# Two-layer image block: dynamic convolution, then local attention with depthwise branch

A Trainium2 kernel in Tile, and a series of changes to it. Each change is traced through the code, then its result is given.

The kernel takes images of 256 channels by 64 x 64 in eight bands of eight rows, and its main loop runs `for g in range(-AHEAD, B * NB)` with eight steps per band. The first layer (small maps, hidden maps, tap weights, group norm) works about a dozen bands ahead of the second layer (attention over 14 x 14 key windows, a depthwise branch and its dynamic weight). TensorE writes PSUM tiles of the tags `gen`, `small`, `sco` and `acc`; ScalarE and VectorE empty them, GpSimd combines results in SBUF, and DRAM tiles carry bands between layouts. `after(n, f)` defers a closure until `advance()` has been called n more times, which fixes the code order under `tc.manual_schedule()`. Tile derives the waits from the tile accesses, and each tag's `bufs` bounds how many of its tiles live at once.

## The inputs

The reference program's inputs, by name, type and shape:

~~~text
x: float32 [8, 256, 64, 64]
L0_conv_w1: float32 [32, 256]
L0_conv_b1: float32 [32]
L0_conv_w2: float32 [32, 256]
L0_conv_b2: float32 [32]
L0_conv_w3: float32 [256, 256]
L0_conv_b3: float32 [256]
L0_conv_bn1_g: float32 [320]
L0_conv_bn1_b: float32 [320]
L0_conv_bn1_m: float32 [320]
L0_conv_bn1_v: float32 [320]
L0_conv_cw1: float32 [32, 320]
L0_conv_bn2_g: float32 [32]
L0_conv_bn2_b: float32 [32]
L0_conv_bn2_m: float32 [32]
L0_conv_bn2_v: float32 [32]
L0_conv_cw2: float32 [288, 32]
L0_conv_cb2: float32 [288]
L1_conv_Wq: float32 [256, 256]
L1_conv_bq: float32 [256]
L1_conv_Wk: float32 [256, 256]
L1_conv_bk: float32 [256]
L1_conv_Wv: float32 [256, 256]
L1_conv_bv: float32 [256]
L1_conv_Wp: float32 [64, 2]
L1_conv_bp: float32 [64]
L1_conv_Wfc: float32 [2304, 256]
L1_conv_w1: float32 [256, 1, 3, 3]
L1_conv_w2: float32 [256, 1, 3, 3]
L1_conv_rate1: float32 []
L1_conv_rate2: float32 []
~~~

## The kernel

This version passes the check below. Parts that the changes do not touch are left out, as marked.

~~~python
from contextlib import ExitStack
import numpy as np
import concourse.bass as bass
import concourse.tile as tile
from concourse import mybir
from concourse.masks import make_identity
from concourse._compat import with_exitstack
F32 = mybir.dt.float32
BF16 = mybir.dt.bfloat16
AF = mybir.ActivationFunctionType
ALU = mybir.AluOpType
AX = mybir.AxisListType
PSUM = bass.MemoryType.PSUM
DRAM = bass.MemoryType.DRAM
P = 128
C = 256
NCT = C // P
H = W = 64
HW = H * W
R = 8
BAND = R * W
NB = H // R
GN_EPS = 1e-5
BN_EPS = 1e-5
REL = 32
KK = 9
NQR = P // REL
SR = R // NQR
SHARE = C // REL
PIECE = SR * W
RUN = (SR - 1) * (W + 2) + W
TG = 2, 3
HP = W + 2
HR = R + 2
HEADS = 4
HD = C // HEADS
KA = 7
PAD = KA // 2
WP = W + 2 * PAD
TQ = 8
NT = W // TQ
NQ = TQ * TQ
RP = R + 2 * PAD
KW = TQ + 2 * PAD
NKEY = KW * KW
CHUNK = R * KW
NPROB = 2 * CHUNK
NEG = -1.0e30
TABLES = "natural_log_exp_and_others"
AHEAD = NB + 4
AHEAD0 = AHEAD + NB + 1
STEPS = NCT * NT // 2
TAPS_AT = (1, 2, 3, 4, 5), (0, 2, 4)
PRODUCTS_AT = ((1, 2),) * 5, ((7, 14, 10), (9, 17, 13), (12, 20, 16))
CB3, CBQ, CBK, CBP, CWP0, CWP1, CW1, CW2, CBV = 0, 1, 2, 3, 4, 5, 6, 15, 24
NCHAN = 25
PG, PB, PM, PV, PB21, PG2, PB2, PM2, PV2, PCB2 = 0, 3, 6, 9, 12, 13, 14, 15, 16, 17
NPAR = 26
RLOC, RR1, RR2 = 0, WP, WP + 1
NROW = WP + 2
def taps(first, last, i, j):
    r0, r1 = max(first, 1 - i), min(last, H + 1 - i)
    return r0, r1, max(0, 1 - j), min(W, W + 1 - j)
@with_exitstack
def conv_layers_kernel(ctx: ExitStack, tc: tile.TileContext, ins: dict, out: bass.AP):
    nc = tc.nc
    x_in = ins["x"]
    B = x_in.shape[0]
    const = ctx.enter_context(tc.tile_pool(name="const", bufs=1))
    def x_tile(use, b, i):
        bufs = {"xs": 1, "xc": 2, "xr": 2}[use]
        return w0.tile([P, NCT, BAND], F32, tag=use, name=f"{use}_{b}_{i}", bufs=bufs)
    def load_x(b, i, use, t=None):
        t = x_tile(use, b, i) if t is None else t
        nc.sync.dma_start(
            out=t, in_=x_in[b].rearrange("(t p) n -> p t n", p=P)[:, :, i * BAND : (i + 1) * BAND]
        )
        return t
    late = []
    def load(name, shape, src=None, now=True):
        t = const.tile(shape, F32, name=f"c_{name}")
        late.append(lambda: nc.scalar.dma_start(out=t, in_=ins[name] if src is None else src))
        if now:
            late.pop()()
        return t
    nc.scalar.preload_act_table_set(TABLES)
    gmat = load("gmat", [P, P])
    par = load("par", [P, NPAR])
    chan = load("chan", [P, NCT, NCHAN], ins["chan"].rearrange("(t p) n -> p t n", p=P))
    rowp = load("rowp", [P, NROW], ins["rowp"].partition_broadcast(P))
    w12 = load("w12", [P, NCT, 2 * REL], ins["w12"].rearrange("(t p) n -> p t n", p=P))
    w3 = load("w3", [P, NCT, C], ins["w3"].rearrange("(t p) n -> p t n", p=P))
    c1 = load("c1", [P, 3, REL])
    gq = load("gq", [P, P])
    gc = load("gc", [P, NCT, P])
    c2 = load("c2", [P, KK, P], now=False)
    wq = load("wq", [P, NCT, C], ins["wq"].rearrange("(t p) n -> p t n", p=P), now=False)
    wk = load("wk", [P, NCT, C], ins["wk"].rearrange("(t p) n -> p t n", p=P), now=False)
    wv = load("wv", [P, NCT, C], ins["wv"].rearrange("(t p) n -> p t n", p=P), now=False)
    wfc_in = ins["wfc"].rearrange("(t p) k n -> p t k n", p=P)
    wfc = load("wfc", [P, NCT, KK - 1, C], wfc_in[:, :, : KK - 1], now=False)
    ident = const.tile([P, P], F32, name="ident")
    make_identity(nc, ident)
    mask = load("mask", [P, NKEY], now=False)
    probs = [const.tile([P, 2, NPROB], F32, name=f"prob_{i}") for i in range(3)]
    x3n = [const.tile([P, R, HP], F32, name=f"x3n_{ct}") for ct in range(NCT)]
    h2n = [const.tile([P, SR, HP], F32, name=f"h2n_{i}") for i in range(2)]
    for t in probs + x3n + h2n:
        nc.gpsimd.memset(t, 0.0)
    def inverse_root(v):
        nc.scalar.activation(v, v, AF.Ln)
        nc.scalar.activation(v, v, AF.Exp, scale=-0.5)
    def rstd_(out_, var, eps):
        nc.vector.tensor_scalar(out_, var, eps, None, ALU.add)
        inverse_root(out_)
    bn1s = const.tile([P, 3], F32, name="bn1s")
    bn1b = const.tile([P, 3], F32, name="bn1b")
    bn2s = const.tile([P, 1], F32, name="bn2s")
    bn2b = const.tile([P, 1], F32, name="bn2b")
    for s, t, g, b_, m, v, n, p in (
        (bn1s, bn1b, PG, PB, PM, PV, 3, P),
        (bn2s, bn2b, PG2, PB2, PM2, PV2, 1, P),
    ):
        rstd_(s, par[:p, v : v + n], BN_EPS)
# ... lines 125 to 127 left out
    bq = const.tile([P, NCT], F32, name="bq")
# ... lines 129 to 131 left out
    bv = const.tile([P, NCT], F32, name="bv")
# ... lines 133 to 135 left out
    pecol = const.tile([P, W], F32, name="pecol")
    perow = const.tile([P, WP], F32, name="perow")
# ... lines 138 to 141 left out
    stat = ctx.enter_context(tc.tile_pool(name="stat", bufs=2))
    w0 = ctx.enter_context(tc.tile_pool(name="l0", bufs=2))
    w1 = ctx.enter_context(tc.tile_pool(name="l1", bufs=2))
    ps = ctx.enter_context(tc.tile_pool(name="ps", bufs=1, space=PSUM))
    dram = ctx.enter_context(tc.tile_pool(name="dram", bufs=3 * NB, space=DRAM))
    def layer1_loads():
        last = w1.tile([P, NCT, 1, C], F32, tag="oc", name="last")
        for f in late:
            f()
        nc.scalar.dma_start(out=last, in_=wfc_in[:, :, KK - 1 :])
        def first():
            nc.vector.tensor_scalar(wv, wv, rate1, None, ALU.mult)
        def difference(kt):
            nc.vector.tensor_sub(wfc[:, kt], wfc[:, kt], last[:, kt].to_broadcast([P, KK - 1, C]))
        return [first, lambda: difference(0), lambda: difference(1)]
    class Image:
        def __init__(self):
            self.x2, self.x3, self.x3q, self.xg, self.xc, self.x1 = {}, {}, {}, {}, {}, {}
            self.yp, self.vc, self.vd, self.vt, self.xr, self.pe = {}, {}, {}, {}, {}, {}
            self.qb, self.kb, self.hid, self.sums = {}, {}, {}, {}
    images = [Image() for b in range(B)]
    place, later = [0], []
    def after(n, f):
        later.append((place[0] + n, f))
    def advance():
        place[0] += 1
        ready = [f for p, f in later if p <= place[0]]
        later[:] = [d for d in later if d[0] > place[0]]
        for f in ready:
            f()
    def gn_affine(sts, means, name, done):
        n = len(sts)
        mv = stat.tile([P, n, 2], F32, name=f"mv_{name}", tag=f"mv{n}")
        for ct, st in enumerate(sts):
            nc.vector.bn_aggr(mv[:, ct, :], st)
        mean, var = mv[:, :, 0], mv[:, :, 1]
        gm, d, sc, bi = (stat.tile([P, n], F32, name=f"{v}_{name}", tag=f"{v}{n}") for v in ("gm", "d", "sc", "bi"))
        def group_means(v, k):
            pg = ps.tile([P, n], F32, name=f"pg_{name}_{k}", tag="gen", bufs=4)
            nc.tensor.matmul(pg, means, v, start=True, stop=True)
            return pg
        def a1():
            pg = group_means(mean, 0)
            after(2, lambda: a2(pg))
        def a2(pg):
            nc.vector.tensor_copy(gm, pg)
            for ct in range(n):
                c = slice(ct, ct + 1)
                nc.vector.tensor_scalar(d[:, c], pg[:, c], mean[:, c], None, ALU.subtract)
                nc.vector.tensor_scalar(d[:, c], d[:, c], d[:, c], var[:, c], ALU.mult, ALU.add)
            after(5, a3)
        def a3():
            pg = group_means(d, 1)
            after(2, lambda: a4(pg))
        def a4(pg):
            nc.vector.tensor_scalar(sc, pg, GN_EPS, None, ALU.add)
            after(2, a5)
        def a5():
            inverse_root(sc)
            after(4, a6)
        def a6():
            for ct in range(n):
                c = slice(ct, ct + 1)
                nc.vector.tensor_scalar(bi[:, c], gm[:, c], sc[:, c], -1.0, ALU.mult, ALU.mult)
            done(sc, bi)
        after(3, a1)
    def first_stats(b, i, use="xs", t=None, n=9):
        im = images[b]
        if i == 0:
            im.st0 = stat.tile([P, NCT, NB, 6], F32, tag="st", name=f"st0_{b}")
        x = load_x(b, i, use, t)
        def take():
            for ct in range(NCT):
                nc.vector.bn_stats(im.st0[:, ct, i, :], x[:, ct, :])
        after(n, take)
        return x
    def scaled_weights(b):
        im = images[b]
        def scale(sc, bi):
            im.w12s = w0.tile([P, NCT, 2 * REL], F32, tag="w12s", name=f"w12s_{b}", bufs=1)
            im.w3s = w0.tile([P, NCT, C], F32, tag="w3s", name=f"w3s_{b}", bufs=1)
            for kt in range(NCT):
                nc.scalar.activation(im.w12s[:, kt], w12[:, kt], AF.Copy, scale=sc[:, kt : kt + 1])
                nc.scalar.activation(im.w3s[:, kt], w3[:, kt], AF.Copy, scale=sc[:, kt : kt + 1])
            after(5, lambda: through(bi))
        def through(bi):
            pb = ps.tile([P, 1 + NCT], F32, tag="gen", name=f"pb_{b}", bufs=4)
            for m, to, w in ((0, 0, w12), (0, 64, w12), (1, 0, w3[:, :, :P]), (2, 0, w3[:, :, P:])):
                for kt in range(NCT):
                    nc.tensor.matmul(
                        pb[to : to + w.shape[2], m : m + 1], w[:, kt], bi[:, kt : kt + 1],
                        start=(kt == 0), stop=(kt == NCT - 1),
                    )
            after(2, lambda: biases(pb))
        def biases(pb):
            im.bias = w0.tile([P, 1 + NCT], F32, tag="bias", name=f"bias_{b}")
            nc.vector.tensor_add(im.bias[:, 0:1], pb[:, 0:1], par[:, PB21 : PB21 + 1])
            for ct in range(NCT):
                nc.vector.tensor_add(
                    im.bias[:, 1 + ct : 2 + ct], pb[:, 1 + ct : 2 + ct], chan[:, ct, CB3 : CB3 + 1]
                )
        gn_affine([im.st0[:, ct] for ct in range(NCT)], gmat, f"a{b}", scale)
    def small_maps(b, i, home):
        im = images[b]
        p12 = home[:, 2 * P :].rearrange("p (r c) -> p r c", r=R // 2)
        for kt in range(NCT):
            for u in range(2):
                nc.tensor.matmul(
                    p12[64 * u : 64 * u + 64], im.w12s[:, kt, :],
                    im.xc[i][:, kt, u * BAND // 2 : (u + 1) * BAND // 2],
                    start=(kt == 0), stop=(kt == NCT - 1),
                )
        im.x2[i] = w0.tile([P, HR, W], F32, tag="x2", name=f"x2_{b}_{i}", bufs=2)
        return lambda u: write_maps(b, i, p12, u)
# ... lines 256 to 280 left out
    def value_maps(b, i, mt, alone):
        im = images[b]
        if mt == 0:
            im.x3[i] = dram.tile([C, R, HP], F32, tag="x3", name=f"x3_{b}_{i}")
        p3 = ps.tile([P, BAND], F32, tag="gen", name=f"p3_{b}_{i}_{mt}", bufs=4)
# ... lines 286 to 294 left out
    def pieces(v, q):
        return v.rearrange("(g s) n -> g s n", s=SHARE)[:, :, q * PIECE : (q + 1) * PIECE]
    def values_by_group(b, i):
        im = images[b]
        t = im.x3q[i] = w0.tile([P, SHARE, SR + 2, HP], F32, tag="x3q", name=f"x3q_{b}_{i}", bufs=2)
        x3 = {j: im.x3[j].rearrange("(g s) r c -> g s r c", s=SHARE) for j in range(max(i - 1, 0), min(i + 2, NB))}
        for q in range(NQR):
# ... lines 302 to 306 left out
            elif q == 0:
                nc.sync.dma_start(out=d[:, :, 0], in_=x3[i - 1][:, :, R - 1])
            if q == NQR - 1 and i == NB - 1:
                nc.gpsimd.memset(d[:, :, SR + 1], 0.0)
            elif q == NQR - 1:
                nc.sync.dma_start(out=d[:, :, SR + 1], in_=x3[i + 1][:, :, 0])
    def x_by_group(b, i, alone):
        tag, pool = ("ex", w1) if alone else ("xg", w0)
        t = pool.tile([P, SHARE, SR, W], F32, tag=tag, name=f"xg_{b}_{i}", bufs=3 if alone else 2)
        images[b].xg[i] = t
        nc.sync.dma_start(out=t.rearrange("p s r c -> p (s r c)"), in_=ins["xg"][b, i])
    def hidden_maps(b, i, alone):
        im = images[b]
        hids = []
        h2 = h2n[i % 2][:, :, :W]
        def hidden(t):
            n = P if t == 0 else 96
            hid = w0.tile([P, R, W], F32, tag="hid", name=f"hid_{b}_{i}_{t}", bufs=2)
            nc.scalar.activation(
                hid[:n], im.x2[i][:n, t : t + R, :], AF.Relu, bias=bn1b[:n, t : t + 1], scale=bn1s[:n, t : t + 1]
            )
            hids.append(hid)
        def conv(home, first, last, start, stop):
            ph = home[:, 2 * P : 3 * P].rearrange("p (r c) -> p r c", r=SR)
            for t in range(first, last):
                n = P if t == 0 else 96
                for q in range(NQR):
                    nc.tensor.matmul(
                        ph[q * REL : (q + 1) * REL], c1[:n, t], hids[t][:n, q * SR : (q + 1) * SR],
                        start=(t == start), stop=(t == stop),
                    )
            return ph
        def relu(v):
            nc.scalar.activation(h2, v, AF.Relu, bias=bn2b, scale=bn2s)
        def one(home):
            ph = conv(home, 0, 2, 0, 1)
            after(1, lambda: hidden(2))
            after(2, lambda: nc.scalar.copy(h2, ph))
        def two(home):
            ph = conv(home, 2, 3, 2, 2)
            after(1, lambda: nc.vector.tensor_add(h2, ph, h2))
            after(3, lambda: relu(h2))
        hidden(0)
        after(3 if alone else 5, lambda: hidden(1))
        if alone:
            home = ps.tile([P, 4 * P], F32, tag="acc", name=f"ph_{b}_{i}")
            after(7, lambda: conv(home, 0, 2, 0, 2))
            after(8, lambda: hidden(2))
            after(12, lambda: after(4, lambda ph=conv(home, 2, 3, 0, 2): relu(ph)))
        return [two, one]
    def tap_weights(b, i, u, alone, at):
        im = images[b]
        first, n = TG[alone] * u, min(TG[alone], KK - TG[alone] * u)
        pw = ps.tile([P, n, SR * HP], F32, tag="gen", name=f"pw_{b}_{i}_{u}", bufs=4)
        for j in range(n):
            nc.tensor.matmul(
                pw[:, j], c2[:, first + j], h2n[i % 2].rearrange("p r c -> p (r c)"), start=True, stop=True
            )
        def product(j):
            k = first + j
            if alone and j == n - 1:
                prod = w1.tile([P, NCT, RP, W], F32, tag="yp", name=f"prod_{b}_{i}_{k}", bufs=3)
                prod = prod.rearrange("p t r c -> p (t r c)")[:, : SHARE * SR * HP]
                prod = prod.rearrange("p (s n) -> p s n", s=SHARE)
            else:
                prod = w0.tile([P, SHARE, SR * HP], F32, tag="prod", name=f"prod_{b}_{i}_{k}", bufs=2)
            at = k // 3 * HP + k % 3
            nc.vector.scalar_tensor_tensor(
                prod[:, :, :RUN], pw[:, j, :RUN].unsqueeze(1).to_broadcast([P, SHARE, RUN]),
                par[:, PCB2 + k : PCB2 + k + 1],
                im.x3q[i].rearrange("p s r c -> p s (r c)")[:, :, at : at + RUN], ALU.add, ALU.mult,
            )
            if alone and j == n - 1:
                after(9, lambda: gather(prod))
            else:
                nc.gpsimd.tensor_add(im.xg[i], im.xg[i], rows(prod))
            if k == KK - 2 + (not alone):
                if alone:
                    after(13, combine)
                after(14 if alone else 7, take)
        def rows(v):
            return v.rearrange("p s (r c) -> p s r c", c=HP)[..., :W]
        def gather(prod):
            if u == 0:
                im.part = score_tile(f"sum_{b}_{i}").rearrange("p t (s r c) -> p t s r c", r=SR, c=W)
            for t in range(2):
                nc.tensor.matmul(
                    im.part[:, t], ident, rows(prod)[:, t * SHARE // 2 : (t + 1) * SHARE // 2],
                    start=(u == 0), stop=(u == KK // n - 1),
                )
        def combine():
            x = im.xg[i].rearrange("p s r c -> p (s r c)")
            nc.vector.tensor_add(x, im.part.rearrange("p t s r c -> p (t s r c)"), x)
        def take():
            x = im.xg[i]
            if i == 0:
                im.st1 = stat.tile([P, 2 * NB, 6], F32, tag="st1", name=f"st1_{b}")
            for t in range(2):
                v = x[:, t * SHARE // 2 : (t + 1) * SHARE // 2].rearrange("p s r c -> p (s r c)")
                nc.vector.bn_stats(im.st1[:, 2 * i + t, :], v)
            im.x1[i] = dram.tile([C, BAND], F32, tag="x1", name=f"x1_{b}_{i}")
            if alone:
                after(9, lambda: keep(nc.scalar))
            else:
                keep(nc.sync)
        def keep(queue):
            for q in range(NQR):
                v = im.xg[i][q * REL : (q + 1) * REL].rearrange("p s r c -> p s (r c)")
                queue.dma_start(out=pieces(im.x1[i], q), in_=v)
        for j in range(n):
            after(at[j], lambda j=j: product(j))
    def norm_rows(b):
        im = images[b]
        def keep(sc, bi):
            both = stat.tile([P, 2], F32, name=f"both_{b}", tag="both")
            nc.vector.tensor_copy(both[:, 0:1], sc)
            nc.vector.tensor_copy(both[:, 1:2], bi)
            after(3, lambda: by_channel(both))
        def by_channel(both):
            pg = ps.tile([P, NCT, 2], F32, tag="gen", name=f"pgc_{b}", bufs=4)
            for ct in range(NCT):
                nc.tensor.matmul(pg[:, ct], gc[:, ct], both, start=True, stop=True)
            after(2, lambda: take(pg))
        def take(pg):
            im.aff = stat.tile([P, NCT, 2], F32, name=f"aff_{b}", tag="aff")
            nc.vector.tensor_copy(im.aff, pg)
        gn_affine([im.st1], gq, f"b{b}", keep)
    def load_rows(b, i):
        im = images[b]
        yp = im.yp[i] = w1.tile([P, NCT, RP, W], F32, tag="yp", name=f"yp_{b}_{i}", bufs=3)
        x1 = {j: im.x1[j].rearrange("(t p) (r c) -> p t r c", p=P, r=R) for j in range(max(i - 1, 0), min(i + 2, NB))}
        for ct in range(NCT):
            nc.sync.dma_start(out=yp[:, ct, PAD : PAD + R], in_=x1[i][:, ct])
            if i:
                nc.sync.dma_start(out=yp[:, ct, :PAD], in_=x1[i - 1][:, ct, R - PAD :])
            if i < NB - 1:
                nc.sync.dma_start(out=yp[:, ct, PAD + R :], in_=x1[i + 1][:, ct, :PAD])
    def normalise(b, i, ct):
        im = images[b]
        v = im.yp[i][:, ct, PAD if i == 0 else 0 : PAD + R if i == NB - 1 else RP]
        nc.scalar.activation(v, v, AF.Identity, bias=im.aff[:, ct, 1:2], scale=im.aff[:, ct, 0:1])
    def strided(v, at, *dims):
        return bass.AP(v.tensor, v.offset + at, [v.ap[0], *dims])
    def value_rows(j):
        first, last = (PAD, R + 1) if j == 0 else (0, R) if j < NB else (R - 1, R + PAD)
        return first, last, first if j < NB else 0
    def values(b, j, half):
        im = images[b]
        if half == 0:
            tag, bufs = ("ex", 3) if (b, j) == (0, 1) else ("vc", 1)
            im.vc[j] = w1.tile([P, R // 2, C], F32, tag=tag, name=f"vc_{b}_{j}", bufs=bufs)
        vc, yp = im.vc[j], im.yp[min(j, NB - 1)]
        first, last, _ = value_rows(j)
        pv = ps.tile([P, 2, C], F32, tag="gen", name=f"pv_{b}_{j}_{half}", bufs=4)
# ... lines 461 to 470 left out
        def take():
            nc.scalar.copy(vc[:, 2 * half : 2 * half + n], pv[:, :n])
        return take
    def store_values(b, j):
        im = images[b]
        vc = im.vc[j]
        vd = im.vd[j] = dram.tile([R + 1, WP, C], F32, tag="v", name=f"vd_{b}_{j}")
# ... lines 478 to 486 left out
    def mirror_rows(b, j):
        vd = images[b].vd[j]
        for d in range(1, PAD + 1):
            to, at = (PAD - d, PAD + d) if j == 0 else (PAD + d, PAD - d)
            nc.sync.dma_start(out=vd[to], in_=vd[at])
    def value_tile(b, j, u):
        im = images[b]
        vd = im.vd[j]
        vt = im.vt[j, u] = w1.tile([CHUNK, 2, C], F32, tag="vt", name=f"vt_{b}_{j}_{u}", bufs=11)
        at, n = (0, R) if j < NB else (1, 2 * PAD)
        for g in range(2):
            c0 = (2 * u + g) * TQ
            nc.sync.dma_start(out=vt[: n * KW, g], in_=vd[at : at + n, c0 : c0 + KW])
    def new_keys(i):
        return 2 * PAD if i else PAD, PAD + R if i == NB - 1 else KW
    def position(b, i):
        first, last = new_keys(i)
        n, a = last - first, i * R + first
        pe = images[b].pe[i] = w1.tile([P, KW - PAD, W], F32, tag="pe", name=f"pe_{b}_{i}", bufs=1)
# ... lines 506 to 513 left out
        kept[i] = dram.tile([P, n, W], F32, tag=f"pe{i}", name=f"pe_{i}", bufs=1)
        after(9, lambda: nc.sync.dma_start(out=kept[i], in_=pe[:, :n]))
    kept = {}
    def key_block(b, i, ct):
        im = images[b]
        if (i, ct) not in im.kb:
            kb = im.kb[i, ct] = w1.tile([P, KW, WP], F32, tag="kb", name=f"kb_{b}_{i}_{ct}", bufs=3)
            if i:
                nc.gpsimd.tensor_copy(kb[:, : 2 * PAD], im.kb[i - 1, ct][:, R:])
    def queries(b, i, ct):
# ... lines 524 to 526 left out
        qb = im.qb[i, ct] = w1.tile([P, NT, TQ, TQ], F32, tag="qb", name=f"qb_{nm}")
        pq = ps.tile([P, R, W], F32, tag="gen", name=f"pq_{nm}", bufs=4)
# ... lines 529 to 537 left out
    def keys(b, i, ct):
# ... lines 539 to 544 left out
        for a in range(first, last, R):
            n = min(R, last - a)
            pk = ps.tile([P, R, W], F32, tag="gen", name=f"pk_{b}_{i}_{ct}_{a}", bufs=4)
# ... lines 548 to 567 left out
        def reflect():
            for d in range(1, PAD + 1):
                to, at = (PAD - d, PAD + d) if i == 0 else (last - 1 + d, last - 1 - d)
                nc.scalar.copy(kb[:, to], kb[:, at])
# ... lines 572 to 574 left out
    def score_tile(nm):
        return ps.tile([P, 2, 512], F32, tag="sco", name=f"sco_{nm}")
    def scores(b, i, ct, m, sco):
        im = images[b]
        qb, kb = im.qb[i, ct], im.kb[i, ct]
        for t in range(2):
            for h in range(2):
                c0 = (2 * m + t) * TQ
                nc.tensor.matmul(
                    score_of(sco, h, m)[half[t]], qb[half[h], 2 * m + t].rearrange("p r c -> p (r c)"),
                    kb[half[h], :, c0 : c0 + KW], start=True, stop=True,
                )
    def score_of(sco, h, m):
        return sco[:, h, m % 2 * NKEY : (m % 2 + 1) * NKEY]
    def masked(nm, m, sco):
        prob = probs[turn[0] % len(probs)]
        turn[0] += 1
        nmax = w1.tile([P, 2], F32, tag="nmax", name=f"nmax_{nm}", bufs=4)
        for h in range(2):
            nc.vector.tensor_tensor_reduce(
                prob[:, h, :NKEY], score_of(sco, h, m), mask, -1.0, 3.0e38, ALU.add, ALU.min, nmax[:, h : h + 1]
            )
        return prob, nmax
    def exponentials(nm, prob, nmax):
        tot = w1.tile([P, 2], F32, tag="tot", name=f"tot_{nm}", bufs=4)
        for h in range(2):
            nc.scalar.activation(
                prob[:, h, :NKEY], prob[:, h, :NKEY], AF.Exp, bias=nmax[:, h : h + 1], scale=-1.0,
                accum_out=tot[:, h : h + 1],
            )
        return tot
    def probabilities(prob, tot):
        nc.vector.reciprocal(tot, tot)
        for h in range(2):
            nc.scalar.activation(prob[:, h, :NKEY], prob[:, h, :NKEY], AF.Copy, scale=tot[:, h : h + 1])
    def transposed(nm, prob):
        ptp = ps.tile([CHUNK, 2, 2, P], F32, tag="gen", name=f"ptp_{nm}", bufs=4)
        for h in range(2):
            for ch in range(2):
                nc.tensor.transpose(ptp[:, h, ch], prob[:, h, ch * CHUNK : (ch + 1) * CHUNK], ident)
        pt = w1.tile([CHUNK, 2, 2, P], F32, tag="pt", name=f"pt_{nm}")
        nc.scalar.copy(pt, ptp)
        return pt
# ... lines 618 to 631 left out
    def small_tile(nm):
        return ps.tile([P, 4 * P], F32, tag="small", name=f"small_{nm}")
    def weigh_steps(steps, home):
        po = home[:, : 2 * P].rearrange("p (s r c) -> p s r c", s=2, r=R)
        return [(a, weighted_values(*a, pt, po)) for a, pt in steps]
    def add_values(b, i, ct, m, po):
        x = images[b].xr[i][:, ct].rearrange("p (r c) -> p r c", r=R)[:, :, 2 * m * TQ : 2 * (m + 1) * TQ]
        nc.vector.scalar_tensor_tensor(x, po, bv[:, ct : ct + 1], x, ALU.add, ALU.add)
    def depthwise_begin(b, i, ct):
# ... lines 641 to 645 left out
        hid = im.hid[i, ct] = w1.tile([P, R + 2, W], F32, tag="hid1", name=f"hid1_{nm}", bufs=3)
        if i:
            nc.scalar.copy(hid[:, 0:2], im.hid[i - 1, ct][:, R : R + 2])
        for ra0, rb0 in ((lo, lo + 1), (lo + 1, hi)) if i == 0 else ((lo, hi),):
            acc = ps.tile([P, R, W], F32, tag="acc", name=f"acc1_{nm}_{ra0}")
            nc.scalar.activation(
                acc[:, : rb0 - ra0], yp[:, ct, PAD + ra0 - r0 : PAD + rb0 - r0], AF.Copy,
                scale=chan[:, ct, CW1 + 4 : CW1 + 5],
            )
            def tap(k, acc=acc, ra0=ra0, rb0=rb0):
                ra, rb, ca, cb = taps(ra0, rb0, k // 3, k % 3)
                o = acc[:, ra - ra0 : rb - ra0, ca:cb]
                dr, dc = k // 3 - 1 + PAD - r0, k % 3 - 1
                nc.vector.scalar_tensor_tensor(
                    o, yp[:, ct, ra + dr : rb + dr, ca + dc : cb + dc],
                    chan[:, ct, CW1 + k : CW1 + k + 1], o, ALU.mult, ALU.add,
                )
            def relu(acc=acc, ra0=ra0, rb0=rb0):
                nc.scalar.activation(hid[:, ra0 - r0 + 1 : rb0 - r0 + 1, :], acc[:, : rb0 - ra0], AF.Relu)
            ks = [k for k in range(KK) if k != 4 and taps(ra0, rb0, k // 3, k % 3)[0] < taps(ra0, rb0, k // 3, k % 3)[1]]
            if rb0 < hi:
                for k in ks:
                    tap(k)
                relu()
        return [lambda k=k: tap(k) for k in ks], relu
    def depthwise_middle(b, i, ct):
        r0 = i * R
        hid = images[b].hid[i, ct]
        acc = ps.tile([P, R, W], F32, tag="acc", name=f"acc2_{b}_{i}_{ct}")
        nc.scalar.activation(acc, hid[:, 1 : R + 1, :], AF.Copy, scale=chan[:, ct, CW2 + 4 : CW2 + 5])
        def tap(k):
            ra, rb, ca, cb = taps(r0, r0 + R, k // 3, k % 3)
            o = acc[:, ra - r0 : rb - r0, ca:cb]
            dr, dc = k // 3 - r0, k % 3 - 1
            nc.vector.scalar_tensor_tensor(
                o, hid[:, ra + dr : rb + dr, ca + dc : cb + dc],
                chan[:, ct, CW2 + k : CW2 + k + 1], o, ALU.mult, ALU.add,
            )
        return [lambda k=k: tap(k) for k in range(KK) if k != 4], acc
    def depthwise_end(b, i, ct, acc):
        oc = w1.tile([P, BAND], F32, tag="oc", name=f"oc_{b}_{i}_{ct}")
        nc.scalar.activation(oc, acc.rearrange("p r c -> p (r c)"), AF.Copy, scale=rate2)
        return oc
    def branch_weights(b, i, ct, m, j, ex):
        pf = ps.tile([P, R, W], F32, tag="gen", name=f"pf_{b}_{i}_{ct}_{m}_{j}", bufs=4)
        for kt in range(NCT):
            nc.tensor.matmul(
                pf, wfc[:, kt, 2 * m + j, ct * P : (ct + 1) * P],
                images[b].yp[i][:, kt, PAD : PAD + R],
                start=(kt == 0), stop=(kt == NCT - 1),
            )
        nc.scalar.activation(ex[:, j].rearrange("p (r c) -> p r c", r=R), pf, AF.Exp)
    def dynamic_sum(b, i, ct, ex, oc):
        tot = w1.tile([P, BAND], F32, tag="tots", name=f"tot_{b}_{i}_{ct}", bufs=1)
        xr = images[b].xr[i]
        engine = nc.vector if (b, i, ct) == (B - 1, NB - 1, NCT - 1) else nc.gpsimd
        engine.tensor_add(tot, ex[:, 1], ex[:, 0])
        engine.tensor_scalar(tot, tot, 1.0, 1.0e37, ALU.add, ALU.min)
        rec = w1.tile([P, BAND // 2], F32, tag="rec", name=f"rec_{b}_{i}_{ct}", bufs=1)
        def quotient(u):
            v = tot[:, u * BAND // 2 : (u + 1) * BAND // 2]
            nc.vector.reciprocal(rec, v)
            after(1, lambda: engine.tensor_mul(v, v, rec))
        def weigh():
            engine.tensor_mul(oc, oc, tot)
            engine.tensor_add(xr[:, ct], xr[:, ct], oc)
            if ct == NCT - 1:
                after(6, store)
        def store():
            nc.sync.dma_start(
                out=out[b].rearrange("(t p) n -> p t n", p=P)[:, :, i * BAND : (i + 1) * BAND], in_=xr
            )
        after(9, lambda: quotient(0))
        after(13, lambda: quotient(1))
        after(15, weigh)
    def beside(g, s):
# ... lines 722 to 743 left out
        for bb, j, d in made:
            if s in d and (j < NB or s == d[0]):
                mid.append(lambda bb=bb, j=j, d=d: values(bb, j, d.index(s)))
            if s == d[1]:
                end.append(lambda bb=bb, j=j: store_values(bb, j))
            if s == d[1] + 1 and j in (0, NB):
                end.append(lambda bb=bb, j=j: mirror_rows(bb, j))
            if s == 7 and j != 1:
                for u in range(NT // 2):
                    end.append(lambda bb=bb, j=j, u=u: value_tile(bb, j, u))
        if g >= 0 and i == 0 and s in (0, 2):
            for u in (s, s + 1):
                mid.append(lambda u=u: value_tile(b, 1, u))
        nxt = [(b, i + 2, 0)] if g >= 0 and i + 2 < NB else []
        if i == NB - 1 and 0 <= b + 1 < B:
            nxt = [(b + 1, 0, 0), (b + 1, 1, 2)]
        for bb, ii, d in nxt:
            if s == d:
                end.append(lambda bb=bb, ii=ii: load_rows(bb, ii))
            if s in (d + 1, d + 2):
                end.append(lambda bb=bb, ii=ii, d=d: normalise(bb, ii, s - d - 1))
        alone = g < 0
        if 0 <= g + AHEAD < B * NB:
            bq_, iq = divmod(g + AHEAD, NB)
            if alone and s == 0:
                mid.append(lambda: small_maps(bq_, iq, small_tile(f"{bq_}_{iq}"))((0, 1)))
            if s == (2 if alone else 0):
                (mid if alone else end).append(lambda: value_maps(bq_, iq, 0, alone))
            if s == (3 if alone else 1):
                mid.append(lambda: value_maps(bq_, iq, 1, alone))
        if 0 <= g + AHEAD - 1 < B * NB and s == (2 if alone else 1):
            bh, ih = divmod(g + AHEAD - 1, NB)
            def hidden():
                parts = hidden_maps(bh, ih, alone)
                if not alone:
                    convs.extend(parts)
            end.append(hidden)
        if 0 <= g + AHEAD - 2 < B * NB and s in TAPS_AT[g < -1]:
            u = TAPS_AT[g < -1].index(s)
            end.append(
                lambda: tap_weights(*divmod(g + AHEAD - 2, NB), u, g < -1, PRODUCTS_AT[g < -1][u])
            )
        return head, mid, end
    def steer(g, s):
        b, i = divmod(g, NB)
        if s == (2 if g >= 0 else 3) and i == NB - 2 and 0 <= b + 1 < B:
            norm_rows(b + 1)
        n = g + AHEAD + 1
        if s == 2 and n % NB == 0 and 0 < n < B * NB:
            scaled_weights(n // NB)
        if s == (3 if g < -1 else 7) and g + AHEAD0 < B * NB:
            first_stats(*divmod(g + AHEAD0, NB), n=40 if g < -1 else 9)
        if s == 5 and 0 <= g + 1 < B * NB:
            bn, inx = divmod(g + 1, NB)
            xr = images[bn].xr[inx] = x_tile("xr", bn, inx)
            nc.sync.dma_start(out=xr, in_=images[bn].x1[inx].rearrange("(t p) n -> p t n", p=P))
        if s == (0 if g < 0 else 4) and 0 <= g + 1 + AHEAD < B * NB:
            bn, inx = divmod(g + 1 + AHEAD, NB)
            if inx not in images[bn].xc:
                images[bn].xc[inx] = load_x(bn, inx, "xc")
        if s == 5 and 0 <= g - 1 + AHEAD < B * NB:
            values_by_group(*divmod(g - 1 + AHEAD, NB))
        if s == 4 and 0 <= g - 1 + AHEAD < B * NB:
            x_by_group(*divmod(g - 1 + AHEAD, NB), g < -2)
    with tc.manual_schedule():
        for i, use in enumerate(("xc", "xc", "xr", "xr", "xs", None, None, None)):
            t = None
            if use is None:
                t = w1.tile([P, NCT, RP, W], F32, tag="yp", name=f"x_{i}", bufs=3)
                t = t.rearrange("p t r c -> p t (r c)")[:, :, :BAND]
            x = first_stats(0, i, use, t)
            if use == "xc":
                images[0].xc[i] = x
            advance()
        for r in range(NB, AHEAD0 - AHEAD):
            first_stats(*divmod(r, NB))
        for _ in range(10):
            advance()
        scaled_weights(0)
        for _ in range(32):
            advance()
        for n, f in enumerate(layer1_loads()):
            after(4 * STEPS * (3 + n), f)
        pending, before, conv, convs, maps = [], None, None, [], []
        for g in range(-AHEAD, B * NB):
            b, i = divmod(g, NB)
            for s in range(STEPS):
# ... lines 831 to 835 left out
                if g >= 0:
                    nm = f"{b}_{i}_{ct}_{m}"
                    weighted = []
                    if m % 2 == 0:
# ... lines 840 to 844 left out
                        if s == 0 and g + AHEAD < B * NB:
                            write = small_maps(*divmod(g + AHEAD, NB), small)
                            mid.append(lambda write=write: write((0,)))
                            maps.append(lambda write=write: write((1,)))
                        if s in (4, 6) and convs:
                            convs.pop()(small)
                        if before is not None:
                            pending.append((before[:-1], transposed(nm, before[-1])))
                    prob, nmax = masked(nm, m, sco) if m % 2 == 0 else odd
                    for a, po in weighted:
# ... lines 855 to 862 left out
                if g >= 0:
                    ex, exb = w1.tile([P, 2, BAND], F32, tag="ex", name=f"ex_{nm}", bufs=3), ex if m else None
                    branch_weights(b, i, ct, m, 0, ex)
                    if m % 2:
                        pending.append((before[:-1], transposed(nm, before[-1])))
                    if m in (0, 2):
                        todo = list(conv[0])
                    for _ in range(2):
                        todo.pop(0)()
                advance()
                if g >= 0:
                    probabilities(prob, tot)
                rest = [f() for f in mid]
                advance()
                for f in rest:
                    if f:
                        f()
                if g >= 0:
                    for _ in range(2 if m % 2 == 0 else len(todo)):
                        todo.pop(0)()
                    before = (b, i, ct, m, prob)
                advance()
                if g >= 0:
                    branch_weights(b, i, ct, m, 1, ex)
                    if exb is not None:
                        after(4, lambda ex=ex, exb=exb: nc.gpsimd.tensor_add(ex, ex, exb))
                    if m == 1:
                        conv[1]()
                        conv = depthwise_middle(b, i, ct)
                    if m == NT // 2 - 1:
                        oc = depthwise_end(b, i, ct, conv[1])
                        after(4, lambda a=(b, i, ct, ex, oc): dynamic_sum(*a))
                if s % 4 == 3 and 0 <= (g * NCT + ct + 1) < B * NB * NCT:
                    gn, cn = divmod(g * NCT + ct + 1, NCT)
                    conv = depthwise_begin(*divmod(gn, NB), cn)
                advance()
                for f in end:
                    f()
                if g >= 0 and m % 2 == 0:
                    odd = masked(f"{b}_{i}_{ct}_{m + 1}", m + 1, sco)
                advance()
        for last in (before, None):
            for a, po in weigh_steps(pending, small_tile(f"end{last is None}")):
                add_values(*a, po)
            pending = [] if last is None else [(last[:-1], transposed("end", last[-1]))]
        for _ in range(40):
            advance()
def _layout(inputs):
    a = {k.replace("L0_conv_", "a_").replace("L1_conv_", "b_"): np.asarray(v) for k, v in inputs.items()}
    f = np.float32
    arr = {"x": a["x"].reshape(a["x"].shape[0], C, HW)}
    quarters = arr["x"].reshape(-1, REL, SHARE, NB, NQR, PIECE)
    arr["xg"] = quarters.transpose(0, 3, 4, 1, 2, 5).reshape(-1, NB, P, SHARE * PIECE)
    arr["w12"] = np.concatenate([a["a_w2"].T, a["a_w1"].T], axis=1)
    arr["w3"] = a["a_w3"].T
    def branch(v):
        o = np.zeros((P, 3) + v.shape[1:], f)
        u = v[REL:].reshape((REL, 3, 3) + v.shape[1:])
        o[:96] = np.moveaxis(u, 2, 0).reshape((96, 3) + v.shape[1:])
        o[96:, 0] = v[:REL]
        return o
    arr["c1"] = branch(a["a_cw1"].T)
    quarter = np.tile(np.eye(REL, dtype=f) / NQR, (NQR, 1))
    arr["gq"] = np.tile(quarter, (1, NQR))
    arr["gc"] = np.repeat(quarter, SHARE, axis=1).reshape(P, NCT, P)
    par = np.zeros((P, NPAR), f)
    for at, n in ((PG, "g"), (PB, "b"), (PM, "m"), (PV, "v")):
        par[:, at : at + 3] = branch(a[f"a_bn1_{n}"])
    par[:, PB21] = np.concatenate([a["a_b2"], a["a_b1"]] * 2)
    for at, n in ((PG2, "g"), (PB2, "b"), (PM2, "m"), (PV2, "v")):
        par[:, at] = np.tile(a[f"a_bn2_{n}"], NQR)
    par[:, PCB2 : PCB2 + KK] = np.tile(a["a_cb2"].reshape(REL, KK), (NQR, 1))
    arr["par"] = par
    c2 = a["a_cw2"].reshape(REL, KK, REL).transpose(2, 1, 0)
    arr["c2"] = np.zeros((P, KK, P), f)
    for q in range(NQR):
        arr["c2"][q * REL : (q + 1) * REL, :, q * REL : (q + 1) * REL] = c2
    chan = np.zeros((C, NCHAN), f)
    chan[:, CB3] = a["a_b3"]
    chan[:, CBQ] = a["b_bq"]
    chan[:, CBK] = a["b_bk"]
    chan[:, CBV] = a["b_bv"]
    chan[:, CBP] = np.tile(a["b_bp"], HEADS)
    chan[:, CWP0 : CWP0 + 2] = np.tile(a["b_Wp"], (HEADS, 1))
    chan[:, CW1 : CW1 + KK] = a["b_w1"].reshape(C, KK)
    chan[:, CW2 : CW2 + KK] = a["b_w2"].reshape(C, KK)
    arr["chan"] = chan
    arr["wq"], arr["wk"], arr["wv"] = a["b_Wq"].T, a["b_Wk"].T, a["b_Wv"].T
    arr["wfc"] = a["b_Wfc"].reshape(C, KK, C)[:, [0, 1, 2, 3, 5, 6, 7, 8, 4]].transpose(2, 1, 0)
    loc = np.pad(np.linspace(-1.0, 1.0, W, dtype=f), PAD, mode="reflect")
    arr["rowp"] = np.concatenate(
        [loc, a["b_rate1"].reshape(1), a["b_rate2"].reshape(1)]
    )
    arr["gmat"] = np.kron(np.eye(P // 8, dtype=f), np.full((8, 8), 0.125, f))
    q, k = np.arange(NQ), np.arange(NKEY)
    dr = k[None] // KW - q[:, None] // TQ
    dc = k[None] % KW - q[:, None] % TQ
    inside = (dr >= 0) & (dr < KA) & (dc >= 0) & (dc < KA)
    arr["mask"] = np.tile(np.where(inside, 0.0, NEG).astype(f), (2, 1))
    return {n: np.ascontiguousarray(v) for n, v in arr.items()}
def kernel(**inputs):
    import concourse.bacc as bacc
    from concourse.bass_utils import run_bass_kernel_spmd
    arrays = _layout(inputs)
    nc = bacc.Bacc("TRN2", target_bir_lowering=False, num_devices=1)
    aps = {
        n: nc.dram_tensor(f"in_{n}", a.shape, mybir.dt.from_np(a.dtype), kind="ExternalInput").ap()
# ... lines 970 to 972 left out
    out = nc.dram_tensor("out_x", shape, F32, kind="ExternalOutput").ap()
# ... lines 974 to 978 left out
~~~

## The check

Each version is built for the chip and then run in the instruction-level simulator with its race detector on. The run must end, and the outputs must be finite and agree with the reference within bounds. A version can fail by a data race (a PSUM bank conflict among them), a semaphore race, a deadlock, NaN or inf, wrong values, a read of memory that it has not written, or a refusal by the build. The simulator fills memory that was never written with NaN and refuses most reads of bytes that still belong to an earlier tile. Tile gives a tile its slot at its first write; tiles of one tag take their slots in the order in which the code first writes them, while other ready work may be reordered; a deadlock over slots is found when the kernel is built.

## Change 1, to the kernel above

~~~diff
--- before.py
+++ after.py
@@ -29,7 +29,7 @@
 SHARE = C // REL
 PIECE = SR * W
 RUN = (SR - 1) * (W + 2) + W
-TG = 2, 3
+HALF = P // 2
 HP = W + 2
 HR = R + 2
 HEADS = 4
@@ -50,8 +50,9 @@
 AHEAD = NB + 4
 AHEAD0 = AHEAD + NB + 1
 STEPS = NCT * NT // 2
-TAPS_AT = (1, 2, 3, 4, 5), (0, 2, 4)
-PRODUCTS_AT = ((1, 2),) * 5, ((7, 14, 10), (9, 17, 13), (12, 20, 16))
+TAPS = (((0, 1), (2, 3)), ((4, 5, 6), (7, 8))), tuple(((k, k + 1, k + 2), ()) for k in (0, 3, 6))
+TAPS_AT = (-1, 3), (0, 2, 4)
+PRODUCTS_AT = ((3, 8, 14, 20), (2, 5, 8, 11, 14)), ((7, 14, 10), (9, 17, 13), (12, 20, 16))
 CB3, CBQ, CBK, CBP, CWP0, CWP1, CW1, CW2, CBV = 0, 1, 2, 3, 4, 5, 6, 15, 24
 NCHAN = 25
 PG, PB, PM, PV, PB21, PG2, PB2, PM2, PV2, PCB2 = 0, 3, 6, 9, 12, 13, 14, 15, 16, 17
@@ -93,7 +94,7 @@
     c1 = load("c1", [P, 3, REL])
     gq = load("gq", [P, P])
     gc = load("gc", [P, NCT, P])
-    c2 = load("c2", [P, KK, P], now=False)
+    c2 = load("c2", [P, KK, HALF], now=False)
     wq = load("wq", [P, NCT, C], ins["wq"].rearrange("(t p) n -> p t n", p=P), now=False)
     wk = load("wk", [P, NCT, C], ins["wk"].rearrange("(t p) n -> p t n", p=P), now=False)
     wv = load("wv", [P, NCT, C], ins["wv"].rearrange("(t p) n -> p t n", p=P), now=False)
@@ -105,7 +106,8 @@
     probs = [const.tile([P, 2, NPROB], F32, name=f"prob_{i}") for i in range(3)]
     x3n = [const.tile([P, R, HP], F32, name=f"x3n_{ct}") for ct in range(NCT)]
     h2n = [const.tile([P, SR, HP], F32, name=f"h2n_{i}") for i in range(2)]
-    for t in probs + x3n + h2n:
+    h2s = const.tile([P, SR, HP], F32, name="h2s")
+    for t in probs + x3n + h2n + [h2s]:
         nc.gpsimd.memset(t, 0.0)
     def inverse_root(v):
         nc.scalar.activation(v, v, AF.Ln)
@@ -145,7 +147,7 @@
     ps = ctx.enter_context(tc.tile_pool(name="ps", bufs=1, space=PSUM))
     dram = ctx.enter_context(tc.tile_pool(name="dram", bufs=3 * NB, space=DRAM))
     def layer1_loads():
-        last = w1.tile([P, NCT, 1, C], F32, tag="oc", name="last")
+        last = w1.tile([P, NCT, 1, C], F32, tag="oc", name="last", bufs=1)
         for f in late:
             f()
         nc.scalar.dma_start(out=last, in_=wfc_in[:, :, KK - 1 :])
@@ -337,6 +339,9 @@
                     )
             return ph
         def relu(v):
+            for a, z in ((0, HALF), (HALF, 0)):
+                o, z = slice(a, a + HALF), slice(z, z + HALF)
+                nc.scalar.activation(h2s[o, :, :W], v[z], AF.Relu, bias=bn2b[z], scale=bn2s[z])
             nc.scalar.activation(h2, v, AF.Relu, bias=bn2b, scale=bn2s)
         def one(home):
             ph = conv(home, 0, 2, 0, 1)
@@ -356,14 +361,30 @@
         return [two, one]
     def tap_weights(b, i, u, alone, at):
         im = images[b]
-        first, n = TG[alone] * u, min(TG[alone], KK - TG[alone] * u)
-        pw = ps.tile([P, n, SR * HP], F32, tag="gen", name=f"pw_{b}_{i}_{u}", bufs=4)
-        for j in range(n):
-            nc.tensor.matmul(
-                pw[:, j], c2[:, first + j], h2n[i % 2].rearrange("p r c -> p (r c)"), start=True, stop=True
-            )
+        lots = TAPS[alone][u]
+        ks = [k for lot in lots for k in lot]
+        n = len(ks)
+        pws = [
+            ps.tile([P, len(lot), SR * HP], F32, tag="gen", name=f"pw_{b}_{i}_{u}_{r}", bufs=4)
+            for r, lot in enumerate(lots) if lot
+        ]
+        side = [slice(0, HALF), slice(HALF, P)]
+        for m in range(len(lots[0])):
+            for q in range(2):
+                for r, lot in enumerate(lots):
+                    if m < len(lot):
+                        h2 = (h2n[i % 2] if q == r else h2s)[side[r]].rearrange("p r c -> p (r c)")
+                        nc.tensor.matmul(pws[r][side[q], m], c2[side[r], lot[m]], h2, start=True, stop=True)
+        weights = [pw[:, m] for pw, lot in zip(pws, lots) for m in range(len(lot))]
+        def keep():
+            kept = w0.tile([P, KK - 4, SR * HP], F32, tag="pw", name=f"kept_{b}_{i}_{u}", bufs=1)
+            for pw, lot, at in zip(pws, lots, (0, len(lots[0]))):
+                nc.scalar.copy(kept[:, at : at + len(lot)], pw)
+            weights[:] = [kept[:, j] for j in range(n)]
+        if not alone:
+            after(1, keep)
         def product(j):
-            k = first + j
+            k = ks[j]
             if alone and j == n - 1:
                 prod = w1.tile([P, NCT, RP, W], F32, tag="yp", name=f"prod_{b}_{i}_{k}", bufs=3)
                 prod = prod.rearrange("p t r c -> p (t r c)")[:, : SHARE * SR * HP]
@@ -372,7 +393,7 @@
                 prod = w0.tile([P, SHARE, SR * HP], F32, tag="prod", name=f"prod_{b}_{i}_{k}", bufs=2)
             at = k // 3 * HP + k % 3
             nc.vector.scalar_tensor_tensor(
-                prod[:, :, :RUN], pw[:, j, :RUN].unsqueeze(1).to_broadcast([P, SHARE, RUN]),
+                prod[:, :, :RUN], weights[j][:, :RUN].unsqueeze(1).to_broadcast([P, SHARE, RUN]),
                 par[:, PCB2 + k : PCB2 + k + 1],
                 im.x3q[i].rearrange("p s r c -> p s (r c)")[:, :, at : at + RUN], ALU.add, ALU.mult,
             )
@@ -683,7 +704,7 @@
             )
         return [lambda k=k: tap(k) for k in range(KK) if k != 4], acc
     def depthwise_end(b, i, ct, acc):
-        oc = w1.tile([P, BAND], F32, tag="oc", name=f"oc_{b}_{i}_{ct}")
+        oc = w1.tile([P, BAND], F32, tag="oc", name=f"oc_{b}_{i}_{ct}", bufs=1)
         nc.scalar.activation(oc, acc.rearrange("p r c -> p (r c)"), AF.Copy, scale=rate2)
         return oc
     def branch_weights(b, i, ct, m, j, ex):
@@ -778,11 +799,15 @@
                 if not alone:
                     convs.extend(parts)
             end.append(hidden)
-        if 0 <= g + AHEAD - 2 < B * NB and s in TAPS_AT[g < -1]:
-            u = TAPS_AT[g < -1].index(s)
-            end.append(
-                lambda: tap_weights(*divmod(g + AHEAD - 2, NB), u, g < -1, PRODUCTS_AT[g < -1][u])
-            )
+        for gt, st in ((g, s), (g + 1, s - STEPS)):
+            front = gt < -1
+            if 0 <= gt + AHEAD - 2 < B * NB and st in TAPS_AT[front]:
+                u = TAPS_AT[front].index(st)
+                end.append(
+                    lambda gt=gt, u=u, front=front: tap_weights(
+                        *divmod(gt + AHEAD - 2, NB), u, front, PRODUCTS_AT[front][u]
+                    )
+                )
         return head, mid, end
     def steer(g, s):
         b, i = divmod(g, NB)
@@ -934,9 +959,10 @@
     par[:, PCB2 : PCB2 + KK] = np.tile(a["a_cb2"].reshape(REL, KK), (NQR, 1))
     arr["par"] = par
     c2 = a["a_cw2"].reshape(REL, KK, REL).transpose(2, 1, 0)
-    arr["c2"] = np.zeros((P, KK, P), f)
+    arr["c2"] = np.zeros((P, KK, HALF), f)
     for q in range(NQR):
-        arr["c2"][q * REL : (q + 1) * REL, :, q * REL : (q + 1) * REL] = c2
+        o = q * REL % HALF
+        arr["c2"][q * REL : (q + 1) * REL, :, o : o + REL] = c2
     chan = np.zeros((C, NCHAN), f)
     chan[:, CB3] = a["a_b3"]
     chan[:, CBQ] = a["b_bq"]
~~~

The change halves `c2` to 64 columns, adds a half-swapped copy `h2s` of the hidden maps, regroups the steady-state taps into paired matmul lots copied to a single-buffered `kept`, and gives `oc` one buffer. Two things are to be checked: whether every product reading one `kept` is issued before the next `keep` writes that slot, and whether all of a band's tap matmuls read `h2s` before `relu` rewrites it.

`keep` runs one advance after `tap_weights` and repoints `weights[:]` at `kept`; the products follow at 3, 8, 14, 20 for group 0 and at 2, 5, 8, 11, 14 for group 1. The calls, at -1 and 3, are four steps apart, and the step body makes six `advance()` calls, one of them in the lines left out, so the next `keep` comes at 24 + 1 = 25. Every reader of the single `pw` slot is issued before its next writer.

`tap_weights` issues its matmuls inside the call. For g >= 0, band n's `relu` follows `two`, popped at s = 6 of g = n - 11; its groups run at s = 7 there and s = 3 of the next g, before the next `relu` at s = 6. In the front, `relu` comes 16 advances after s = 2, while the previous band's last group, at s = 4 or s = 3, is twelve or six advances on. One `h2s` therefore suffices.

`oc`, now one slot, is last read by `weigh` at 4 + 15 = 19 advances and rewritten after four steps, at 24.

Verdict: it passes the check.

Result: the version passed the check.

## Change 2, on top of change 1

~~~diff
--- before.py
+++ after.py
@@ -800,12 +800,12 @@
                     convs.extend(parts)
             end.append(hidden)
         for gt, st in ((g, s), (g + 1, s - STEPS)):
-            front = gt < -1
-            if 0 <= gt + AHEAD - 2 < B * NB and st in TAPS_AT[front]:
-                u = TAPS_AT[front].index(st)
+            alone = gt < -1
+            if 0 <= gt + AHEAD - 2 < B * NB and st in TAPS_AT[alone]:
+                u = TAPS_AT[alone].index(st)
                 end.append(
-                    lambda gt=gt, u=u, front=front: tap_weights(
-                        *divmod(gt + AHEAD - 2, NB), u, front, PRODUCTS_AT[front][u]
+                    lambda gt=gt, u=u, alone=alone: tap_weights(
+                        *divmod(gt + AHEAD - 2, NB), u, alone, PRODUCTS_AT[alone][u]
                     )
                 )
         return head, mid, end
~~~

The change renames the loop variable `front` in `beside` to `alone`, in the conditions, the lambda defaults and the `tap_weights` arguments. Two things are to be checked: whether each deferred `tap_weights` lambda holds the `gt`, `u` and `alone` of its own loop pass, and whether `hidden` and the `value_maps` lambdas, when run, read the same `alone` that their scheduling conditions used.

Each loop pass assigns `alone = gt < -1` and, if its condition holds, appends `lambda gt=gt, u=u, alone=alone:`, whose defaults are evaluated then. Every `tap_weights` lambda keeps its own pass's values, so the first place holds.

`hidden` has no default and reads `beside`'s local when it runs. Its condition saw `alone = g < 0`; the last pass, gt = g + 1, leaves g < -2. At g = -2 and -1, `hidden` and the `value_maps` lambdas are scheduled under True and run under False. `hidden_maps` for (1, 1) and (1, 2) then issues `hidden(0)`, queues `hidden(1)` and leaves the rest to `[two, one]`, which go onto `convs`. From g = 0 each new band pushes two at s = 1 and pops those same two at s = 4 and 6, so the four come out only from g = B * NB - 11.

On this path only `one` queues `hidden(2)`, the last printed reader of `x2`. Both `x2` slots stay with (1, 1) and (1, 2) when `write_maps` needs one for (1, 3) at g = -1, s = 0. Their `hidden(2)` tiles follow (1, 3)'s first tile in tag `hid`, and that tile reads (1, 3)'s `x2`. The circle is closed.

Verdict: it deadlocks.

Result: the version deadlocked.

~~~text
DeadlockException: Deadlock detected!
Tile x2_1_3_1527 (needed by I-1528, InstActivation from kernel.py::265) is waiting for a slot of tag 'x2' of pool 'l0' (bufs=2); all of that tag's slots are held by x2_1_1_1252, x2_1_2_1378.
Tile prod_1_1_3_1577 (needed by I-1578, InstTensorScalarPtr from kernel.py::395) is waiting for a slot of tag 'prod' of pool 'l0' (bufs=2); all of that tag's slots are held by prod_1_1_1_1547, prod_1_1_2_1553.
If the tiles on a line above must be live at the same time, raise bufs= for their tag or give some of them another tag.
  line 1000, in kernel: with tile.TileContext(nc) as tc:
~~~

## Change 3, on top of change 1

~~~diff
--- before.py
+++ after.py
@@ -50,9 +50,9 @@
 AHEAD = NB + 4
 AHEAD0 = AHEAD + NB + 1
 STEPS = NCT * NT // 2
-TAPS = (((0, 1), (2, 3)), ((4, 5, 6), (7, 8))), tuple(((k, k + 1, k + 2), ()) for k in (0, 3, 6))
-TAPS_AT = (-1, 3), (0, 2, 4)
-PRODUCTS_AT = ((3, 8, 14, 20), (2, 5, 8, 11, 14)), ((7, 14, 10), (9, 17, 13), (12, 20, 16))
+TAPS = (((0, 1), (2,)), ((3,), (4,)), ((5,), (6,)), ((7,), (8,))), tuple(((k, k + 1, k + 2), ()) for k in (0, 3, 6))
+TAPS_AT = (-1, 1, 3, 5), (0, 2, 4)
+PRODUCTS_AT = ((1, 2, 3), (1, 2), (1, 2), (1, 2)), ((7, 14, 10), (9, 17, 13), (12, 20, 16))
 CB3, CBQ, CBK, CBP, CWP0, CWP1, CW1, CW2, CBV = 0, 1, 2, 3, 4, 5, 6, 15, 24
 NCHAN = 25
 PG, PB, PM, PV, PB21, PG2, PB2, PM2, PV2, PCB2 = 0, 3, 6, 9, 12, 13, 14, 15, 16, 17
@@ -376,13 +376,6 @@
                         h2 = (h2n[i % 2] if q == r else h2s)[side[r]].rearrange("p r c -> p (r c)")
                         nc.tensor.matmul(pws[r][side[q], m], c2[side[r], lot[m]], h2, start=True, stop=True)
         weights = [pw[:, m] for pw, lot in zip(pws, lots) for m in range(len(lot))]
-        def keep():
-            kept = w0.tile([P, KK - 4, SR * HP], F32, tag="pw", name=f"kept_{b}_{i}_{u}", bufs=1)
-            for pw, lot, at in zip(pws, lots, (0, len(lots[0]))):
-                nc.scalar.copy(kept[:, at : at + len(lot)], pw)
-            weights[:] = [kept[:, j] for j in range(n)]
-        if not alone:
-            after(1, keep)
         def product(j):
             k = ks[j]
             if alone and j == n - 1:
@@ -390,7 +383,7 @@
                 prod = prod.rearrange("p t r c -> p (t r c)")[:, : SHARE * SR * HP]
                 prod = prod.rearrange("p (s n) -> p s n", s=SHARE)
             else:
-                prod = w0.tile([P, SHARE, SR * HP], F32, tag="prod", name=f"prod_{b}_{i}_{k}", bufs=2)
+                prod = w0.tile([P, SHARE, SR * HP], F32, tag="prod", name=f"prod_{b}_{i}_{k}", bufs=3)
             at = k // 3 * HP + k % 3
             nc.vector.scalar_tensor_tensor(
                 prod[:, :, :RUN], weights[j][:, :RUN].unsqueeze(1).to_broadcast([P, SHARE, RUN]),
@@ -817,7 +810,7 @@
         if s == 2 and n % NB == 0 and 0 < n < B * NB:
             scaled_weights(n // NB)
         if s == (3 if g < -1 else 7) and g + AHEAD0 < B * NB:
-            first_stats(*divmod(g + AHEAD0, NB), n=40 if g < -1 else 9)
+            first_stats(*divmod(g + AHEAD0, NB), n=40 if g < -1 else 15)
         if s == 5 and 0 <= g + 1 < B * NB:
             bn, inx = divmod(g + 1, NB)
             xr = images[bn].xr[inx] = x_tile("xr", bn, inx)
@@ -903,7 +896,7 @@
                     if f:
                         f()
                 if g >= 0:
-                    for _ in range(2 if m % 2 == 0 else len(todo)):
+                    for _ in range(1 if m % 2 == 0 else len(todo)):
                         todo.pop(0)()
                     before = (b, i, ct, m, prob)
                 advance()
~~~

The change splits the steady-state taps into four smaller groups whose products read PSUM directly, drops `kept`, gives `prod` three buffers, and moves some `first_stats` and depthwise work later. Two things are to be checked: whether products free their `pw` tiles before other `gen` tiles need more than four slots, and whether the tap group at step 5 reads `h2s` before the next band's `relu` overwrites it.

A steady group writes two `gen` tiles at the end of step 7, 1, 3 or 5. Its products come 1, 2 and, in group 0, 3 advances later, while groups are two steps, twelve advances, apart. In code order only one steady group's two `pw` tiles are live at a time, leaving two slots. At the hand-over the front's last group, at s = 4 of g = -2, holds its one tile until 20 advances on, past the first steady group at 18, so one slot is left there. Of the tiles printed for these windows, `ptp`, `pf` and `pv` are emptied by `nc.scalar.copy(pt, ptp)`, an `AF.Exp` activation and the `take` of `values`, none of which reads a product. The three `prod` slots take group 0's three products, whose `nc.gpsimd.tensor_add` calls are issued with them. None of these slots waits on a later reader.

The group at s = 5 issues its matmuls inside `tap_weights`. For g >= 0 the next band's `two` is popped at s = 6 and its `relu` follows three advances later. At g = -1 the next band uses the `alone` path: `hidden_maps` is called at s = 2 and `relu` comes 12 + 4 = 16 advances on. With six advances a step, one of them in the lines left out, s = 5 is eighteen on, two after that `relu`. For g >= 0 Tile holds the rewrite of `h2s` behind the reads of the group at s = 5.

Verdict: it passes the check.

Result: the version passed the check.

## Change 4, on top of change 1

~~~diff
--- before.py
+++ after.py
@@ -50,7 +50,7 @@
 AHEAD = NB + 4
 AHEAD0 = AHEAD + NB + 1
 STEPS = NCT * NT // 2
-TAPS = (((0, 1), (2, 3)), ((4, 5, 6), (7, 8))), tuple(((k, k + 1, k + 2), ()) for k in (0, 3, 6))
+TAPS = (((0, 1), (2, 3)), ((4, 5, 6), (7, 8))), tuple(((k, k + 1), (k + 2,)) for k in (0, 3, 6))
 TAPS_AT = (-1, 3), (0, 2, 4)
 PRODUCTS_AT = ((3, 8, 14, 20), (2, 5, 8, 11, 14)), ((7, 14, 10), (9, 17, 13), (12, 20, 16))
 CB3, CBQ, CBK, CBP, CWP0, CWP1, CW1, CW2, CBV = 0, 1, 2, 3, 4, 5, 6, 15, 24
@@ -106,8 +106,8 @@
     probs = [const.tile([P, 2, NPROB], F32, name=f"prob_{i}") for i in range(3)]
     x3n = [const.tile([P, R, HP], F32, name=f"x3n_{ct}") for ct in range(NCT)]
     h2n = [const.tile([P, SR, HP], F32, name=f"h2n_{i}") for i in range(2)]
-    h2s = const.tile([P, SR, HP], F32, name="h2s")
-    for t in probs + x3n + h2n + [h2s]:
+    h2s = [const.tile([P, SR, HP], F32, name=f"h2s_{i}") for i in range(2)]
+    for t in probs + x3n + h2n + h2s:
         nc.gpsimd.memset(t, 0.0)
     def inverse_root(v):
         nc.scalar.activation(v, v, AF.Ln)
@@ -341,7 +341,7 @@
         def relu(v):
             for a, z in ((0, HALF), (HALF, 0)):
                 o, z = slice(a, a + HALF), slice(z, z + HALF)
-                nc.scalar.activation(h2s[o, :, :W], v[z], AF.Relu, bias=bn2b[z], scale=bn2s[z])
+                nc.scalar.activation(h2s[i % 2][o, :, :W], v[z], AF.Relu, bias=bn2b[z], scale=bn2s[z])
             nc.scalar.activation(h2, v, AF.Relu, bias=bn2b, scale=bn2s)
         def one(home):
             ph = conv(home, 0, 2, 0, 1)
@@ -366,14 +366,14 @@
         n = len(ks)
         pws = [
             ps.tile([P, len(lot), SR * HP], F32, tag="gen", name=f"pw_{b}_{i}_{u}_{r}", bufs=4)
-            for r, lot in enumerate(lots) if lot
+            for r, lot in enumerate(lots)
         ]
         side = [slice(0, HALF), slice(HALF, P)]
         for m in range(len(lots[0])):
             for q in range(2):
                 for r, lot in enumerate(lots):
                     if m < len(lot):
-                        h2 = (h2n[i % 2] if q == r else h2s)[side[r]].rearrange("p r c -> p (r c)")
+                        h2 = (h2n if q == r else h2s)[i % 2][side[r]].rearrange("p r c -> p (r c)")
                         nc.tensor.matmul(pws[r][side[q], m], c2[side[r], lot[m]], h2, start=True, stop=True)
         weights = [pw[:, m] for pw, lot in zip(pws, lots) for m in range(len(lot))]
         def keep():
@@ -800,12 +800,12 @@
                     convs.extend(parts)
             end.append(hidden)
         for gt, st in ((g, s), (g + 1, s - STEPS)):
-            front = gt < -1
-            if 0 <= gt + AHEAD - 2 < B * NB and st in TAPS_AT[front]:
-                u = TAPS_AT[front].index(st)
+            alone = gt < -1
+            if 0 <= gt + AHEAD - 2 < B * NB and st in TAPS_AT[alone]:
+                u = TAPS_AT[alone].index(st)
                 end.append(
-                    lambda gt=gt, u=u, front=front: tap_weights(
-                        *divmod(gt + AHEAD - 2, NB), u, front, PRODUCTS_AT[front][u]
+                    lambda gt=gt, u=u, alone=alone: tap_weights(
+                        *divmod(gt + AHEAD - 2, NB), u, alone, PRODUCTS_AT[alone][u]
                     )
                 )
         return head, mid, end
~~~

The change splits each front tap group into two lots, doubles `h2s` into a pair indexed by band parity, and renames `front` in `beside` to `alone`. Two things are to be checked: whether `hidden` and the `value_maps` lambdas run with the `alone` under which they were scheduled, and whether the front's two `pw` tiles per group leave enough of the four `gen` slots for the tiles written before their products.

`hidden` and the `value_maps` lambdas read `alone` from the frame of `beside` when they run; only the `tap_weights` lambda binds it as a default. Their conditions saw `alone = g < 0`, but the last loop pass, gt = g + 1, leaves it at g < -2. At g = -2 and -1 they are scheduled under True and run under False. `hidden_maps` for (1, 1) and (1, 2) then queues no `conv` and no `hidden(2)`; its parts go to `convs`. Later bands push and pop their own two on top, so these four run only from g = B * NB - 11.

Until `one` issues `hidden(2)`, the two `x2` slots belong to (1, 1) and (1, 2). `write_maps` of (1, 3) needs one at g = -1, s = 0. Those `hidden(2)` tiles come after (1, 3)'s first tile in tag `hid`, and that tile reads (1, 3)'s `x2`: a circle.

A front group's two `pw` tiles take two of four `gen` slots, and the second group's are still held when the third writes its two, at s = 4. No tile of this circle has that tag, so that count does not decide.

Verdict: it deadlocks.

Result: the version deadlocked.

~~~text
DeadlockException: Deadlock detected!
Tile x2_1_3_1556 (needed by I-1557, InstActivation from kernel.py::265) is waiting for a slot of tag 'x2' of pool 'l0' (bufs=2); all of that tag's slots are held by x2_1_1_1275, x2_1_2_1404.
Tile prod_1_1_3_1606 (needed by I-1607, InstTensorScalarPtr from kernel.py::395) is waiting for a slot of tag 'prod' of pool 'l0' (bufs=2); all of that tag's slots are held by prod_1_1_1_1576, prod_1_1_2_1582.
If the tiles on a line above must be live at the same time, raise bufs= for their tag or give some of them another tag.
  line 1000, in kernel: with tile.TileContext(nc) as tc:
~~~

## Change 5, on top of change 3

~~~diff
--- before.py
+++ after.py
@@ -793,12 +793,12 @@
                     convs.extend(parts)
             end.append(hidden)
         for gt, st in ((g, s), (g + 1, s - STEPS)):
-            front = gt < -1
-            if 0 <= gt + AHEAD - 2 < B * NB and st in TAPS_AT[front]:
-                u = TAPS_AT[front].index(st)
+            alone = gt < -1
+            if 0 <= gt + AHEAD - 2 < B * NB and st in TAPS_AT[alone]:
+                u = TAPS_AT[alone].index(st)
                 end.append(
-                    lambda gt=gt, u=u, front=front: tap_weights(
-                        *divmod(gt + AHEAD - 2, NB), u, front, PRODUCTS_AT[front][u]
+                    lambda gt=gt, u=u, alone=alone: tap_weights(
+                        *divmod(gt + AHEAD - 2, NB), u, alone, PRODUCTS_AT[alone][u]
                     )
                 )
         return head, mid, end
~~~

The change replaces the name `front` with `alone` in the tap-scheduling loop of `beside`, leaving its expressions otherwise as they were. Two things are to be checked: whether `convs` holds only the two parts of the current band whenever `convs.pop()(small)` runs, given the `alone` that `hidden` reads, and whether `TAPS_AT`, `PRODUCTS_AT` and `tap_weights` all receive the same `alone` for a given `gt`.

`convs` is a list used as a stack: `hidden` extends it with `[two, one]` when its `alone` is False, and `convs.pop()(small)` runs at s = 4 and 6 for g >= 0. `hidden` reads `beside`'s local at run time. The loop's last pass, gt = g + 1, leaves that at g < -2, although the condition `s == (2 if alone else 1)` saw g < 0. At g = -2 and -1 the parts of (1, 1) and (1, 2) are therefore pushed, and four entries lie under every later band's two. They are popped only from g = B * NB - 11, when no band pushes any more.

With `alone` False, `hidden(2)`, the last printed reader of a band's `x2`, is queued only by `one`. Both `x2` slots thus stay with (1, 1) and (1, 2), and `write_maps` of (1, 3) asks for one at g = -1, s = 0. In tag `hid` their `hidden(2)` tiles come after (1, 3)'s first tile, which reads the `x2` still waiting. None of these tiles can move.

`TAPS_AT`, `PRODUCTS_AT` and `tap_weights` do agree: the lambda's default `alone=alone` fixes the value its own pass tested.

Verdict: it deadlocks.

Result: the version deadlocked.

~~~text
DeadlockException: Deadlock detected!
Tile x2_1_3_1528 (needed by I-1529, InstActivation from kernel.py::265) is waiting for a slot of tag 'x2' of pool 'l0' (bufs=2); all of that tag's slots are held by x2_1_1_1252, x2_1_2_1378.
If the tiles on a line above must be live at the same time, raise bufs= for their tag or give some of them another tag.
  line 993, in kernel: with tile.TileContext(nc) as tc:
~~~
